# Fused layernorm, memory attention and SVD-expert attention kernel: split-bf16 scores, a two-slot PSUM ring and per-engine software pipelines

A Trainium2 kernel in raw Bass, reviewed for correctness before it was run.

## The reference

~~~python
import numpy as np
import jax
import jax.numpy as jnp
def _softmax(x, axis=-1):
    return jax.nn.softmax(x, axis=axis)
def _gelu(x):
    return jax.nn.gelu(x, approximate=True)
def _silu(x):
    return jax.nn.silu(x)
def _sigmoid(x):
    return jax.nn.sigmoid(x)
def _layernorm(x, axis=-1, eps=1e-05):
    m = jnp.mean(x, axis=axis, keepdims=True)
    v = jnp.var(x, axis=axis, keepdims=True)
    return (x - m) / jnp.sqrt(v + eps)
def _scatter_add(tgt, idx, src, axis=0):
    return tgt.at[idx].add(src)
def _segment_sum(src, seg, n):
    return jax.ops.segment_sum(src, seg, n)
kernel_name = 'mk_prb_d1_jaxref_r8_94a32c'
def setup_inputs(seed: int=0):
    np.random.seed(seed)
    _w = jnp.asarray
    def _L0_attn_setup():
        import jax, jax.numpy as jnp
        import numpy as np
        D_MODEL, N_QUERY, N_HEAD = (128, 2, 8)
        D_HEAD = D_MODEL // (N_QUERY * N_HEAD)
        KV = D_HEAD * N_HEAD
        def _reference_tuple_inner(x, Wq, Wk, Wv, memory, memory_norm, memory_weight):
            B, S, _ = x.shape
            QH = N_QUERY * N_HEAD
            scale = 1.0 / jnp.sqrt(jnp.float32(D_HEAD))
            q = x @ Wq
            k = x @ Wk
            v = x @ Wv
            q4 = q.reshape(B, S, QH, D_HEAD)
            k4 = jnp.repeat(k.reshape(B, S, N_HEAD, D_HEAD), N_QUERY, axis=2)
            v4 = jnp.repeat(v.reshape(B, S, N_HEAD, D_HEAD), N_QUERY, axis=2)
            scores = jnp.einsum('bsnd,btnd->bnst', q4, k4) * scale
            probs = jax.nn.softmax(scores, axis=-1)
            a_dot = jnp.einsum('bnst,btnd->bsnd', probs, v4)
            sigma_q = jax.nn.elu(q.reshape(B, S, N_QUERY, KV))
            num = sigma_q @ memory
            den = (sigma_q @ memory_norm)[..., None]
            a_mem = (num / den).reshape(B, S, QH, D_HEAD)
            sigma_k = jax.nn.elu(k)
            retrieved = sigma_k @ memory / (sigma_k @ memory_norm)[..., None]
            new_memory = memory + jnp.einsum('bsk,bsv->kv', sigma_k, v - retrieved)
            new_memory_norm = memory_norm + jnp.sum(sigma_k, axis=(0, 1))
            w = jax.nn.sigmoid(memory_weight)
            out = (a_dot * (1.0 - w) + a_mem * w).reshape(B, S, D_MODEL)
            return (out, new_memory, new_memory_norm)
        key = jax.random.key(seed)
        ks = jax.random.split(key, 6)
        B, S = (2, 256)
        x = jax.random.normal(ks[0], (B, S, D_MODEL), jnp.float32)
        Wq = jax.random.normal(ks[1], (D_MODEL, D_MODEL), jnp.float32) / np.sqrt(D_MODEL)
        Wk = jax.random.normal(ks[2], (D_MODEL, KV), jnp.float32) / np.sqrt(D_MODEL)
        Wv = jax.random.normal(ks[3], (D_MODEL, KV), jnp.float32) / np.sqrt(D_MODEL)
        memory = jax.random.normal(ks[4], (KV, KV), jnp.float32)
        memory_norm = jnp.ones((KV,), jnp.float32)
        memory_weight = jnp.ones((1,), jnp.float32)
        return {'x': x, 'Wq': Wq, 'Wk': Wk, 'Wv': Wv, 'memory': memory, 'memory_norm': memory_norm, 'memory_weight': memory_weight}
    _L0_attn_in = _L0_attn_setup()
    def _L0_ffn_setup():
        import jax, jax.numpy as jnp
        import numpy as np
        E, TOPK, R = (8, 2, 16)
        D, H, GH = (128, 16, 32)
        HD = D // H
        SCALE = HD ** (-0.5)
        def _svd_moe(x, Wm, U, S, V, b, idx, gates):
            main = jnp.einsum('bsd,od->bso', x, Wm)
            Ug, Sg, Vg = (U[idx], S[idx], V[idx])
            xv = jnp.einsum('bsd,bkrd->bksr', x, Vg)
            xvs = xv * Sg[:, :, None, :]
            eo = jnp.einsum('bksr,bkor->bkso', xvs, Ug)
            expert = jnp.einsum('bkso,bk->bso', eo, gates)
            return main + expert + b
        key = jax.random.key(seed)
        ks = jax.random.split(key, 32)
        B, S = (32, 257)
        inp = {'hidden_states': jax.random.normal(ks[0], (B, S, D), jnp.float32)}
        inp['gw1'] = jax.random.normal(ks[1], (GH, D), jnp.float32) * 0.02
        inp['gb1'] = jnp.zeros((GH,), jnp.float32)
        inp['gw2'] = jax.random.normal(ks[2], (E, GH), jnp.float32) * 0.02
        inp['gb2'] = jnp.zeros((E,), jnp.float32)
        i = 3
        for p in ('q', 'k', 'v', 'o'):
            inp[p + 'Wm'] = jax.random.normal(ks[i], (D, D), jnp.float32) * 0.02
            i += 1
            inp[p + 'U'] = jax.random.normal(ks[i], (E, D, R), jnp.float32) * 0.02
            i += 1
            inp[p + 'S'] = jax.random.normal(ks[i], (E, R), jnp.float32) * 0.1
            i += 1
            inp[p + 'V'] = jax.random.normal(ks[i], (E, R, D), jnp.float32) * 0.02
            i += 1
            inp[p + 'b'] = jnp.zeros((D,), jnp.float32)
        return inp
    _L0_ffn_in = _L0_ffn_setup()
    _d = {'L0_attn_x': _L0_attn_in['x'], 'L0_attn_Wq': _L0_attn_in['Wq'], 'L0_attn_Wk': _L0_attn_in['Wk'], 'L0_attn_Wv': _L0_attn_in['Wv'], 'L0_attn_memory': _L0_attn_in['memory'], 'L0_attn_memory_norm': _L0_attn_in['memory_norm'], 'L0_attn_memory_weight': _L0_attn_in['memory_weight'], 'L0_ffn_gw1': _L0_ffn_in['gw1'], 'L0_ffn_gb1': _L0_ffn_in['gb1'], 'L0_ffn_gw2': _L0_ffn_in['gw2'], 'L0_ffn_gb2': _L0_ffn_in['gb2'], 'L0_ffn_qWm': _L0_ffn_in['qWm'], 'L0_ffn_qU': _L0_ffn_in['qU'], 'L0_ffn_qS': _L0_ffn_in['qS'], 'L0_ffn_qV': _L0_ffn_in['qV'], 'L0_ffn_qb': _L0_ffn_in['qb'], 'L0_ffn_kWm': _L0_ffn_in['kWm'], 'L0_ffn_kU': _L0_ffn_in['kU'], 'L0_ffn_kS': _L0_ffn_in['kS'], 'L0_ffn_kV': _L0_ffn_in['kV'], 'L0_ffn_kb': _L0_ffn_in['kb'], 'L0_ffn_vWm': _L0_ffn_in['vWm'], 'L0_ffn_vU': _L0_ffn_in['vU'], 'L0_ffn_vS': _L0_ffn_in['vS'], 'L0_ffn_vV': _L0_ffn_in['vV'], 'L0_ffn_vb': _L0_ffn_in['vb'], 'L0_ffn_oWm': _L0_ffn_in['oWm'], 'L0_ffn_oU': _L0_ffn_in['oU'], 'L0_ffn_oS': _L0_ffn_in['oS'], 'L0_ffn_oV': _L0_ffn_in['oV'], 'L0_ffn_ob': _L0_ffn_in['ob']}
    _x0 = _d['L0_attn_x']
    _d['L0_attn_x'] = jax.random.normal(jax.random.fold_in(jax.random.key(seed), 1), (4, 1024, 128), dtype=_x0.dtype)
    del _x0
    return _d
def reference(L0_attn_x, L0_attn_Wq, L0_attn_Wk, L0_attn_Wv, L0_attn_memory, L0_attn_memory_norm, L0_attn_memory_weight, L0_ffn_gw1, L0_ffn_gb1, L0_ffn_gw2, L0_ffn_gb2, L0_ffn_qWm, L0_ffn_qU, L0_ffn_qS, L0_ffn_qV, L0_ffn_qb, L0_ffn_kWm, L0_ffn_kU, L0_ffn_kS, L0_ffn_kV, L0_ffn_kb, L0_ffn_vWm, L0_ffn_vU, L0_ffn_vS, L0_ffn_vV, L0_ffn_vb, L0_ffn_oWm, L0_ffn_oU, L0_ffn_oS, L0_ffn_oV, L0_ffn_ob):
    def _L0_attn_ref(x, Wq, Wk, Wv, memory, memory_norm, memory_weight):
        import jax, jax.numpy as jnp
        import numpy as np
        D_MODEL, N_QUERY, N_HEAD = (128, 2, 8)
        D_HEAD = D_MODEL // (N_QUERY * N_HEAD)
        KV = D_HEAD * N_HEAD
        def _reference_tuple_inner(x, Wq, Wk, Wv, memory, memory_norm, memory_weight):
            B, S, _ = x.shape
            QH = N_QUERY * N_HEAD
            scale = 1.0 / jnp.sqrt(jnp.float32(D_HEAD))
            q = x @ Wq
            k = x @ Wk
            v = x @ Wv
            q4 = q.reshape(B, S, QH, D_HEAD)
            k4 = jnp.repeat(k.reshape(B, S, N_HEAD, D_HEAD), N_QUERY, axis=2)
            v4 = jnp.repeat(v.reshape(B, S, N_HEAD, D_HEAD), N_QUERY, axis=2)
            scores = jnp.einsum('bsnd,btnd->bnst', q4, k4) * scale
            probs = jax.nn.softmax(scores, axis=-1)
            a_dot = jnp.einsum('bnst,btnd->bsnd', probs, v4)
            sigma_q = jax.nn.elu(q.reshape(B, S, N_QUERY, KV))
            num = sigma_q @ memory
            den = (sigma_q @ memory_norm)[..., None]
            a_mem = (num / den).reshape(B, S, QH, D_HEAD)
            sigma_k = jax.nn.elu(k)
            retrieved = sigma_k @ memory / (sigma_k @ memory_norm)[..., None]
            new_memory = memory + jnp.einsum('bsk,bsv->kv', sigma_k, v - retrieved)
            new_memory_norm = memory_norm + jnp.sum(sigma_k, axis=(0, 1))
            w = jax.nn.sigmoid(memory_weight)
            out = (a_dot * (1.0 - w) + a_mem * w).reshape(B, S, D_MODEL)
            return (out, new_memory, new_memory_norm)
        return _reference_tuple_inner(x, Wq, Wk, Wv, memory, memory_norm, memory_weight)[0]
    def _L0_ffn_ref(hidden_states, gw1, gb1, gw2, gb2, qWm, qU, qS, qV, qb, kWm, kU, kS, kV, kb, vWm, vU, vS, vV, vb, oWm, oU, oS, oV, ob):
        import jax, jax.numpy as jnp
        import numpy as np
        E, TOPK, R = (8, 2, 16)
        D, H, GH = (128, 16, 32)
        HD = D // H
        SCALE = HD ** (-0.5)
        def _svd_moe(x, Wm, U, S, V, b, idx, gates):
            main = jnp.einsum('bsd,od->bso', x, Wm)
            Ug, Sg, Vg = (U[idx], S[idx], V[idx])
            xv = jnp.einsum('bsd,bkrd->bksr', x, Vg)
            xvs = xv * Sg[:, :, None, :]
            eo = jnp.einsum('bksr,bkor->bkso', xvs, Ug)
            expert = jnp.einsum('bkso,bk->bso', eo, gates)
            return main + expert + b
        B, S, _ = hidden_states.shape
        pooled = hidden_states.mean(axis=1)
        h = jax.nn.relu(pooled @ gw1.T + gb1)
        logits = h @ gw2.T + gb2
        top_vals, top_idx = jax.lax.top_k(logits, TOPK)
        gates = jax.nn.softmax(top_vals, axis=-1)
        q = _svd_moe(hidden_states, qWm, qU, qS, qV, qb, top_idx, gates) * SCALE
        k = _svd_moe(hidden_states, kWm, kU, kS, kV, kb, top_idx, gates)
        v = _svd_moe(hidden_states, vWm, vU, vS, vV, vb, top_idx, gates)
        def shp(t):
            return t.reshape(B, S, H, HD).transpose(0, 2, 1, 3)
        q, k, v = (shp(q), shp(k), shp(v))
        attn = jax.nn.softmax(jnp.einsum('bhsd,bhtd->bhst', q, k), axis=-1)
        ctx = jnp.einsum('bhst,bhtd->bhsd', attn, v)
        ctx = ctx.transpose(0, 2, 1, 3).reshape(B, S, D)
        out = _svd_moe(ctx, oWm, oU, oS, oV, ob, top_idx, gates)
        return out
    x = L0_attn_x
    xn = _layernorm(x, axis=-1)
    x = x + _L0_attn_ref(xn, L0_attn_Wq, L0_attn_Wk, L0_attn_Wv, L0_attn_memory, L0_attn_memory_norm, L0_attn_memory_weight) + _L0_ffn_ref(xn, L0_ffn_gw1, L0_ffn_gb1, L0_ffn_gw2, L0_ffn_gb2, L0_ffn_qWm, L0_ffn_qU, L0_ffn_qS, L0_ffn_qV, L0_ffn_qb, L0_ffn_kWm, L0_ffn_kU, L0_ffn_kS, L0_ffn_kV, L0_ffn_kb, L0_ffn_vWm, L0_ffn_vU, L0_ffn_vS, L0_ffn_vV, L0_ffn_vb, L0_ffn_oWm, L0_ffn_oU, L0_ffn_oS, L0_ffn_oV, L0_ffn_ob)
    return x
_drawn_inputs = setup_inputs
def setup_inputs(seed=0):
    import zlib
    import numpy as np
    out = dict(_drawn_inputs(seed))
    spreads = {'L0_attn_memory_norm': (1.0, 0.2),
     'L0_ffn_gb1': (0.0, 2.0),
     'L0_ffn_gb2': (0.0, 0.8),
     'L0_ffn_qb': (0.0, 2.0),
     'L0_ffn_kb': (0.0, 2.0),
     'L0_ffn_vb': (0.0, 2.0),
     'L0_ffn_ob': (0.0, 2.0)}
    factors = {'L0_attn_Wk': 64.0,
     'L0_attn_Wv': 64.0,
     'L0_ffn_gw1': 64.0,
     'L0_ffn_gw2': 64.0,
     'L0_ffn_qWm': 8.0,
     'L0_ffn_qU': 8.0,
     'L0_ffn_qS': 8.0,
     'L0_ffn_qV': 8.0,
     'L0_ffn_kWm': 8.0,
     'L0_ffn_kU': 8.0,
     'L0_ffn_kS': 8.0,
     'L0_ffn_kV': 8.0,
     'L0_ffn_vWm': 8.0,
     'L0_ffn_vU': 29.547,
     'L0_ffn_vS': 29.948,
     'L0_ffn_vV': 28.057,
     'L0_ffn_oWm': 8.0,
     'L0_ffn_oU': 23.422,
     'L0_ffn_oS': 22.661,
     'L0_ffn_oV': 25.323}
    for name, (base, spread) in spreads.items():
        noise = np.random.default_rng([zlib.crc32(name.encode()), seed]).standard_normal(out[name].shape)
        drawn = base * np.exp(spread * noise) if base else spread * noise
        out[name] = jnp.asarray(drawn.astype(out[name].dtype))
    for name, factor in factors.items():
        out[name] = (out[name] * factor).astype(out[name].dtype)
    return out
~~~

## The kernel

A first version; none has passed the check yet.

The kernel normalises x, computes the expert gates, and folds each batch's gated low-rank experts into dense weights. It projects q, k and v for both attention branches. Each q and k is split into three bf16 parts, so that one 48-row bf16 matmul gives nearly fp32 scores. A lookahead pass finds row maxima, which enter the exponent matmul as two extra operand rows. A ones column in v gives the softmax sums, and a last phase mixes memory attention, dot attention, expert output and residual.

~~~python
import concourse.bass as bass
from concourse import mybir
from contextlib import ExitStack
FP32 = mybir.dt.float32
BF16 = mybir.dt.bfloat16
ALU = mybir.AluOpType
ACT = mybir.ActivationFunctionType
AX = mybir.AxisListType
def attention_mix_kernel(nc, x, w_attn, w_main, u_t, v_er, s_er, b_qkv, b_o, g_w1, g_b1, g_w2, g_b2,
                         mem_aug, mem_w, ident_in, before_in, out):
    B, S, D = x.shape
    E = g_w2.shape[1]
    GH = g_w1.shape[1]
    HD = 8
    NH = D // HD
    T = S // 128
    J = 4
    HG = NH // J
    NG = B * 2 * HG
    NU = 2 * NG
    HQ = S // 2
    ST = HQ // 128
    SCALE = float(HD) ** -0.5
    EPS = 1e-5
    PARTS = 3
    BLOCKS = 6
    KR = BLOCKS * HD
    KS = KR + 2
    Q_RUNS = [(0, 3, 0), (3, 2, 0), (5, 1, 0)]
    K_RUNS = [(0, 3, 0), (3, 2, 1), (5, 1, 2)]
    LOADS = 2 * (len(Q_RUNS) + len(K_RUNS))
    SHIFTS = 8
    WEIGHTS = 15
    q_parts = nc.dram_tensor("q_parts", (NG, J, PARTS, HD, S), BF16, kind="Internal").ap()
    k_parts = nc.dram_tensor("k_parts", (NG, J, PARTS, HD, S), BF16, kind="Internal").ap()
    ctx = ExitStack()
    with ctx:
        def sb(name, shape, dt=FP32, stack=ctx):
            return stack.enter_context(nc.sbuf_tensor(name, shape, dt))
        def sem(name):
            return ctx.enter_context(nc.semaphore(name))
        x_all = sb("x_all", [128, B * T, D])
        v_all = sb("v_all", [128, NG, T, J, HD + 1])
        wo_all = sb("wo_all", [128, B, D])
        w_a = sb("w_a", [128, 3, D])
        w_m = sb("w_m", [128, 4, D])
        u_sb = sb("u_sb", [128, 4, D])
        v_sb = sb("v_sb", [128, 4, D])
        s_sb = sb("s_sb", [128, 4])
        bias = sb("bias", [128, 3])
        ob_row = sb("ob_row", [128, D])
        gw1 = sb("gw1", [128, GH])
        gb1 = sb("gb1", [GH, 1])
        gw2 = sb("gw2", [GH, E])
        gb2 = sb("gb2", [B, E])
        mem_sb = sb("mem_sb", [128, 2 * (D // 2 + 1)])
        mw = sb("mw", [128, 4])
        ident = sb("ident", [128, 128])
        before = sb("before", [B, E, E])
        v_now = sb("v_now", [128, 2, T, J, 32])
        exp_q = sb("exp_q", [128, 2, 2, S], BF16)
        exp_k = sb("exp_k", [128, 2, 2, S], BF16)
        max_q = sb("max_q", [128, 2, 2, S], BF16)
        max_k = sb("max_k", [128, 2, 2, S], BF16)
        neg_max = sb("neg_max", [128, 2, 16])
        shift_hi = sb("shift_hi", [16, 2, 128], BF16)
        shift_lo = sb("shift_lo", [16, 2, 128], BF16)
        pv_sb = sb("pv_sb", [128, 2, HQ])
        sum_inv = sb("sum_inv", [128, 2, ST, J])
        psum = ctx.enter_context(nc.psum_tensor("psum", [128, 8 * 512], FP32))
        def bank(n, k=1):
            return psum[:, n * 512:(n + k) * 512]
        x_loaded = sem("x_loaded")
        w_loaded = sem("w_loaded")
        init_done = sem("init_done")
        stats_done = sem("stats_done")
        var_ready = sem("var_ready")
        std_ready = sem("std_ready")
        rstd_step = sem("rstd_step")
        xn_ready = sem("xn_ready")
        xt_ready = sem("xt_ready")
        xt_evac = sem("xt_evac")
        gate_pe = sem("gate_pe")
        gate_dve = sem("gate_dve")
        gate_act = sem("gate_act")
        ug_scaled = sem("ug_scaled")
        ug_ready = sem("ug_ready")
        weff_mm = sem("weff_mm")
        w_ready = sem("w_ready")
        xnow_ready = sem("xnow_ready")
        proj_ready = sem("proj_ready")
        full_ready = sem("full_ready")
        rest_ready = sem("rest_ready")
        mid_ready = sem("mid_ready")
        lo_ready = sem("lo_ready")
        stored = sem("stored")
        neg_ready = sem("neg_ready")
        tanh_ready = sem("tanh_ready")
        elu_step = sem("elu_step")
        elu_ready = sem("elu_ready")
        v_mm = sem("v_mm")
        v_evac = sem("v_evac")
        mem_mm = sem("mem_mm")
        mem_step = sem("mem_step")
        amem_ready = sem("amem_ready")
        x_step = sem("x_step")
        max_loaded = sem("max_loaded")
        exp_loaded = sem("exp_loaded")
        shift_loaded = sem("shift_loaded")
        v_staged = sem("v_staged")
        scores_ready = sem("scores_ready")
        exp_done = sem("exp_done")
        pv_done = sem("pv_done")
        pv_evac = sem("pv_evac")
        ring_full = sem("ring_full")
        ring_free = sem("ring_free")
        hi_done = sem("hi_done")
        inv_done = sem("inv_done")
        ctx_gathered = sem("ctx_gathered")
        ct_ready = sem("ct_ready")
        ct_evac = sem("ct_evac")
        moe_ready = sem("moe_ready")
        mix_ready = sem("mix_ready")
        out_ready = sem("out_ready")
        out_stored = sem("out_stored")
        prep = ExitStack()
        xnt_all = sb("xnt_all", [128, B, S], stack=prep)
        xnt = sb("xnt", [128, S], stack=prep)
        xn = sb("xn", [128, T, D], stack=prep)
        bn_st = sb("bn_st", [128, B * T, 6], stack=prep)
        bn_mv = sb("bn_mv", [128, B * T, 2], stack=prep)
        rstd = sb("rstd", [128, 4, B * T], stack=prep)
        pooled = sb("pooled", [128, 2 * B], stack=prep)
        pooled_b = sb("pooled_b", [128, B], stack=prep)
        gate_h = sb("gate_h", [GH, B], stack=prep)
        logits = sb("logits", [B, E], stack=prep)
        gate_s = sb("gate_s", [B, 8], stack=prep)
        above = sb("above", [B, E, E], stack=prep)
        ties = sb("ties", [B, E, E], stack=prep)
        rank = sb("rank", [B, E], stack=prep)
        gate_e = sb("gate_e", [B, E], stack=prep)
        gates = sb("gates", [B, E], stack=prep)
        gate_rep = sb("gate_rep", [B, E, 128 // E], stack=prep)
        gate_er = sb("gate_er", [128, B], stack=prep)
        gs = sb("gs", [128, 4], stack=prep)
        ug = sb("ug", [128, 4, D], stack=prep)
        w_now = sb("w_now", [128, 4, D], stack=prep)
        full = sb("full", [128, 4, S], stack=prep)
        rest = sb("rest", [128, 4, S], stack=prep)
        part_hi = sb("part_hi", [128, 4, S], BF16, stack=prep)
        part_mid = sb("part_mid", [128, 4, S], BF16, stack=prep)
        part_lo = sb("part_lo", [128, 4, S], BF16, stack=prep)
        elu_a = sb("elu_a", [128, S], stack=prep)
        elu_t = sb("elu_t", [128, S], stack=prep)
        elu_e = xn[:, :, :].rearrange("p t d -> p (t d)")
        a_mem = sb("a_mem", [128, T, 2, D // 2], stack=prep)
        mem_inv = sb("mem_inv", [128, 2, T, 2], stack=prep)
        prep.close()
        p_exp = sb("p_exp", [128, 2, J, HQ])
        ctx_all = sb("ctx_all", [128, NU, ST, J * HD])
        ctx_b = sb("ctx_b", [128, T, D])
        ctx_t = sb("ctx_t", [128, S])
        mixed = sb("mixed", [128, T, D])
        result = sb("result", [128, T, D])
        vm = bank(4, 4).rearrange("p (t n) -> p t n", t=T)
        LEAD = 2
        FIRST, LAST = -LEAD * T, NU * T
        PERIOD = 4 * T
        ROUNDS = (LAST - LEAD * T - T) // PERIOD
        LOOP_FROM = T
        LOOP_TO = LOOP_FROM + ROUNDS * PERIOD
        END = LAST + T
        def has_max(s):
            return 0 <= s // T + LEAD < NU
        def has_scores(s):
            return 0 <= s < LAST
        def has_pv(s):
            return 0 <= s - 1 < LAST
        def has_shift(s):
            return s % T == 2 and 0 <= s // T + 1 < NU
        def has_out(s):
            return s % T == 5 and 0 <= s // T - 1 < NU
        entry, entries_before, n = {}, {}, 0
        for s in range(FIRST, END):
            entries_before[s] = n
            for kind, here in (("shift", has_shift(s)), ("out", has_out(s)), ("max", has_max(s)),
                               ("max2", has_max(s))):
                if here:
                    entry[kind, s] = n
                    n += 1
        n_entries = n
        PER_ROUND = entries_before[LOOP_FROM + PERIOD] - entries_before[LOOP_FROM]
        def slot(e):
            return bank(2 + 2 * (e % 2), 2)
        def stream(eng, substep):
            for s in range(FIRST, LOOP_FROM):
                substep(s, lambda base, step: base)
            with eng.Fori(0, ROUNDS) as i:
                for s in range(LOOP_FROM, LOOP_FROM + PERIOD):
                    substep(s, lambda base, step: i * step + base)
            for s in range(LOOP_TO, END):
                substep(s, lambda base, step: base)
        def groups(eng, step_of_group):
            step_of_group(0, lambda base, step: base)
            rounds = (NG - 3) // 2
            with eng.Fori(0, rounds) as i:
                for g in (1, 2):
                    step_of_group(g, lambda base, step: i * step + base)
            for g in range(1 + 2 * rounds, NG):
                step_of_group(g, lambda base, step: base)
        def load_operand(eng, dst, slot_no, parts, group, runs, done):
            for h in range(2):
                rows = parts[group].rearrange("(p h) c d s -> h (c d) p s", h=2)[h]
                for block, count, part in runs:
                    at = 64 * h + HD * block
                    eng.dma_start(dst[at:at + HD * count, slot_no, :, :],
                                  rows[HD * part:HD * (part + count)]).then_inc(done, 16)
        block = ctx.enter_context(nc.Block())
        @block.sync
        def _(sp):
            for b in range(B):
                sp.dma_start(x_all[:, b * T:(b + 1) * T, :],
                             x[b].rearrange("(t p) d -> p t d", p=128)).then_inc(x_loaded, 16)
            with sp.Fori(0, B) as b:
                for k in range(4):
                    sp.wait_ge(lo_ready, b * 4 + (k + 1))
                    for c, part in enumerate((part_hi, part_mid, part_lo)):
                        dst, at = ((q_parts, c), (k_parts, PARTS - 1 - c))[k % 2]
                        sp.dma_start(
                            dst[bass.ds(b * (2 * HG) + (k // 2) * HG, HG), :, at, :, :]
                            .rearrange("g j d s -> (g j) d s"), part[:, k, :]).then_inc(stored, 16)
            sp.wait_ge(stored, 16 * PARTS * 4 * B)
            sp.wait_ge(init_done, 2)
            for g in range(2):
                load_operand(sp, max_q, g, q_parts, g, Q_RUNS, max_loaded)
                load_operand(sp, max_k, g, k_parts, g, K_RUNS, max_loaded)
                if g == 0:
                    load_operand(sp, exp_q, 0, q_parts, 0, Q_RUNS, exp_loaded)
                    load_operand(sp, exp_k, 0, k_parts, 0, K_RUNS, exp_loaded)
            def place_shift(unit, g, at):
                s = (unit - 1) * T + 2
                sp.wait_ge(ring_free, at(entry["shift", s] + 1, PER_ROUND))
                half = unit % 2
                for c, src in enumerate((shift_hi, shift_lo)):
                    for h in range(2):
                        row = 64 * h + KR + c
                        for p in range(2):
                            first = (2 * h + p) * ST
                            sp.dma_start(exp_q[row:row + 1, g % 2, p, half * HQ:(half + 1) * HQ],
                                         src[first:first + ST, half, :]).then_inc(shift_loaded, 16)
            place_shift(0, 0, lambda base, step: base)
            def group(g, at):
                if g + 1 < NG:
                    sp.wait_ge(scores_ready, at(8 * T * g + 1, 16 * T))
                    load_operand(sp, exp_q, (g + 1) % 2, q_parts, at(g + 1, 2), Q_RUNS, exp_loaded)
                    load_operand(sp, exp_k, (g + 1) % 2, k_parts, at(g + 1, 2), K_RUNS, exp_loaded)
                if g + 2 < NG:
                    sp.wait_ge(ring_full, at(entries_before[2 * T * g] + 1, PER_ROUND))
                    load_operand(sp, max_q, g % 2, q_parts, at(g + 2, 2), Q_RUNS, max_loaded)
                    load_operand(sp, max_k, g % 2, k_parts, at(g + 2, 2), K_RUNS, max_loaded)
                place_shift(2 * g + 1, g, at)
                if g + 1 < NG:
                    place_shift(2 * g + 2, g + 1, at)
            groups(sp, group)
            with sp.Fori(0, B) as b:
                sp.wait_ge(out_ready, b + 1)
                sp.dma_start(out[b].rearrange("(t p) d -> p t d", p=128), result[:, :, :]).then_inc(out_stored, 16)
            sp.wait_ge(out_stored, 16 * B)
        @block.gpsimd
        def _(pool):
            pool.memset(v_all[:, :, :, :, :], 1.0).then_inc(init_done, 1)
            pool.memset(v_now[:, :, :, :, :], 0.0).then_inc(init_done, 1)
            pool.wait_ge(w_loaded, 16 * WEIGHTS)
            with pool.Fori(0, B) as b:
                pool.wait_ge(xt_evac, 2 * B)
                pool.wait_ge(v_mm, b)
                pool.tensor_copy(xnt[:, :], xnt_all[:, b, :]).then_inc(xnow_ready, 1)
                for k in range(4):
                    pool.wait_ge(mid_ready, b * 4 + (k + 1))
                    pool.tensor_tensor(part_lo[:, k, :], rest[:, k, :], part_mid[:, k, :],
                                       ALU.subtract).then_inc(lo_ready, 1)
                am = a_mem[:, :, :, :].rearrange("p t a c -> p t (a c)")
                pool.wait_ge(amem_ready, b + 1)
                pool.tensor_tensor(am, am, ob_row[:, :].unsqueeze(1).to_broadcast([128, T, D]),
                                   ALU.add).then_inc(x_step, 1)
                here = x_all[:, bass.ds(b * T, T), :]
                pool.wait_ge(x_step, b * 2 + 1)
                pool.wait_ge(w_loaded, 16 * WEIGHTS)
                pool.tensor_tensor(here, here, am, ALU.add).then_inc(x_step, 1)
            def stage_v(g, at):
                pool.tensor_copy(v_now[:, g % 2, :, :, 0:HD + 1],
                                 v_all[:, at(g, 2), :, :, :]).then_inc(v_staged, 1)
            pool.wait_ge(v_evac, B)
            for g in range(2):
                stage_v(g, lambda base, step: base)
            with pool.Fori(0, (NG - 2) // 2) as i:
                for g in (2, 3):
                    pool.wait_ge(pv_done, i * (4 * T) + 2 * T * (g - 1))
                    stage_v(g, lambda base, step: i * step + base)
            with pool.Fori(0, B) as b:
                pool.wait_ge(mix_ready, b + 1)
                pool.wait_ge(x_step, 2 * B)
                pool.tensor_tensor(mixed[:, :, :], mixed[:, :, :], x_all[:, bass.ds(b * T, T), :],
                                   ALU.add).then_inc(x_step, 1)
        @block.scalar
        def _(act):
            weights = [(w_a[:, :, :], w_attn), (w_m[:, :, :], w_main), (u_sb[:, :, :], u_t), (v_sb[:, :, :], v_er),
                     (s_sb[:, :], s_er), (bias[:, :], b_qkv), (gw1[:, :], g_w1), (gb1[:, :], g_b1),
                     (gw2[:, :], g_w2), (mem_sb[:, :], mem_aug), (ident[:, :], ident_in),
                     (before[:, :, :], before_in), (ob_row[:, :], b_o.partition_broadcast(128)),
                     (gb2[:, :], g_b2.partition_broadcast(B)), (mw[:, 0:1], mem_w.partition_broadcast(128))]
            for dst, src in weights:
                act.dma_start(dst, src).then_inc(w_loaded, 16)
            act.wait_ge(var_ready, 1)
            nc.scalar.activation(rstd[:, 1, :], rstd[:, 0, :], ACT.Sqrt).then_inc(std_ready, 1)
            with act.Fori(0, B) as b:
                for h in range(2):
                    act.wait_ge(xt_ready, b * 2 + (h + 1))
                    nc.scalar.activation(xnt_all[:, b, h * HQ:(h + 1) * HQ], bank(h), ACT.Identity,
                                         accum_out=pooled[:, bass.ds(b * 2 + h, 1)]).then_inc(xt_evac, 1)
            act.wait_ge(gate_dve, 3)
            nc.scalar.activation(gate_e[:, :], logits[:, :], ACT.Exp, bias=gate_s[:, 0:1]).then_inc(gate_act, 1)
            act.wait_ge(w_loaded, 16 * WEIGHTS)
            nc.scalar.activation(mw[:, 1:2], mw[:, 0:1], ACT.Exp, scale=-1.0).then_inc(gate_act, 1)
            with act.Fori(0, B) as b:
                act.wait_ge(stored, b * (16 * PARTS * 4))
                act.wait_ge(elu_ready, b)
                act.wait_ge(rest_ready, b * 4)
                def evacuate(k):
                    act.wait_ge(proj_ready, b * 4 + (k + 1))
                    src = bank(2 * (k % 2), 2)
                    off = bias[:, k % 2:k % 2 + 1] if k >= 2 else 0.0
                    nc.scalar.activation(full[:, k, :], src, ACT.Identity, bias=off)
                    nc.scalar.activation(part_hi[:, k, :], src, ACT.Identity, bias=off).then_inc(full_ready, 1)
                evacuate(0)
                evacuate(1)
                act.wait_ge(full_ready, b * 4 + 1)
                act.wait_ge(mem_mm, b)
                nc.scalar.activation(elu_a[:, :], full[:, 0, :], ACT.Relu, scale=-1.0).then_inc(neg_ready, 1)
                act.wait_ge(neg_ready, b + 1)
                nc.scalar.activation(elu_t[:, :], elu_a[:, :], ACT.Tanh, scale=-0.5)
                nc.scalar.activation(elu_e, elu_a[:, :], ACT.Exp, scale=-1.0).then_inc(tanh_ready, 1)
                evacuate(2)
                evacuate(3)
                act.wait_ge(v_mm, b + 1)
                act.wait_ge(init_done, 1)
                for branch in range(2):
                    for hg in range(HG):
                        src = vm[:, :, (1 - branch) * D + hg * J * HD:(1 - branch) * D + (hg + 1) * J * HD]
                        last = nc.scalar.activation(
                            v_all[:, b * (2 * HG) + (branch * HG + hg), :, :, 0:HD],
                            src.rearrange("p t (j d) -> p t j d", j=J), ACT.Identity)
                last.then_inc(v_evac, 1)
            def substep(s, at):
                if has_scores(s):
                    if s >= 2:
                        act.wait_ge(pv_done, at(s - 1, PERIOD))
                    for m, j in enumerate((0, 2, 1, 3)):
                        n = J * s + m
                        act.wait_ge(scores_ready, at(n + 1, J * PERIOD))
                        nc.scalar.activation(p_exp[:, s % 2, j, :], bank(n % 2), ACT.Exp,
                                             scale=SCALE).then_inc(exp_done, 1)
                unit = s // T - 1
                if s % T == 0 and 0 <= unit < NU:
                    act.wait_ge(pv_done, at(s, PERIOD))
                    if unit >= 2:
                        act.wait_ge(ring_full, at(entry["out", (unit - 1) * T + 5] + 1, PER_ROUND))
                    nc.scalar.activation(pv_sb[:, unit % 2, :], bank(6 + unit % 2),
                                         ACT.Identity).then_inc(pv_evac, 1)
            stream(act, substep)
            act.wait_ge(ring_free, n_entries)
            with act.Fori(0, B) as b:
                act.wait_ge(ct_ready, b)
                for hg in range(HG):
                    last = nc.scalar.activation(
                        ctx_b[:, :, hg * J * HD:(hg + 1) * J * HD].rearrange("p (h t) c -> p h t c", h=2),
                        ctx_all[:, bass.ds(b * (4 * HG) + (2 * HG + 2 * hg), 2), :, :], ACT.Identity)
                last.then_inc(ctx_gathered, 1)
                act.wait_ge(ct_ready, b + 1)
                act.wait_ge(moe_ready, b)
                nc.scalar.activation(ctx_t[:, :], bank(0, 2), ACT.Identity, bias=bias[:, 2:3]).then_inc(ct_evac, 1)
        @block.tensor
        def _(pe):
            pe.wait_ge(w_loaded, 16 * WEIGHTS)
            with pe.Fori(0, B) as b:
                pe.wait_ge(xt_evac, b * 2)
                for h in range(2):
                    pe.wait_ge(xn_ready, b * 2 + (h + 1))
                    for t in range(ST):
                        last = nc.tensor.transpose(bank(h)[:, t * 128:(t + 1) * 128], xn[:, h * ST + t, :],
                                                   ident[:, :])
                    last.then_inc(xt_ready, 1)
            pe.wait_ge(gate_dve, 1)
            nc.tensor.matmul(bank(2)[0:GH, 0:B], gw1[:, :], pooled_b[:, :], start=True, stop=True).then_inc(gate_pe, 1)
            pe.wait_ge(gate_dve, 2)
            nc.tensor.matmul(bank(3)[0:B, 0:E], gate_h[:, :], gw2[:, :], start=True, stop=True).then_inc(gate_pe, 1)
            pe.wait_ge(gate_dve, 4)
            nc.tensor.matmul(bank(2)[:, 0:B], gate_rep[:, :, :].rearrange("b e r -> b (e r)"), ident[0:B, 0:B],
                             start=True, stop=True).then_inc(gate_pe, 1)
            pe.wait_ge(gate_dve, 5)
            with pe.Fori(0, B) as b:
                pe.wait_ge(ug_ready, b + 1)
                pe.wait_ge(amem_ready, b)
                for w in range(4):
                    last = nc.tensor.matmul(bank(4)[:, w * D:(w + 1) * D], v_sb[:, w, :], ug[:, w, :],
                                            start=True, stop=True)
                last.then_inc(weff_mm, 1)
                pe.wait_ge(xnow_ready, b + 1)
                pe.wait_ge(full_ready, b * 4)
                def project(k, w):
                    if k >= 2:
                        pe.wait_ge(full_ready, b * 4 + (k - 1))
                    for h in range(2):
                        last = nc.tensor.matmul(bank(2 * (k % 2) + h), w, xnt[:, h * HQ:(h + 1) * HQ],
                                                start=True, stop=True)
                    last.then_inc(proj_ready, 1)
                project(0, w_a[:, 0, :])
                project(1, w_a[:, 1, :])
                pe.wait_ge(w_ready, b + 1)
                project(2, w_now[:, 0, :])
                project(3, w_now[:, 1, :])
                for t in range(T):
                    last = nc.tensor.matmul(vm[:, t, :], xnt[:, t * 128:(t + 1) * 128],
                                            w_now[:, 2:4, :].rearrange("p w o -> p (w o)"), start=True, stop=True)
                last.then_inc(v_mm, 1)
                pe.wait_ge(elu_ready, b + 1)
                pe.wait_ge(v_evac, b + 1)
                for t in range(T):
                    last = nc.tensor.matmul(vm[:, t, 0:mem_sb.shape[1]], elu_a[:, t * 128:(t + 1) * 128], mem_sb[:, :],
                                            start=True, stop=True)
                last.then_inc(mem_mm, 1)
            pe.wait_ge(amem_ready, B)
            pe.wait_ge(full_ready, 4 * B)
            def claim(e, at):
                if e >= 2:
                    pe.wait_ge(ring_free, at(e - 1, PER_ROUND))
            def substep(s, at):
                unit, kt = s // T, s % T
                if has_shift(s):
                    e = entry["shift", s]
                    claim(e, at)
                    pe.wait_ge(ring_free, at(entry["max2", unit * T - 1] + 1, PER_ROUND))
                    nc.tensor.matmul(slot(e)[0:16, 0:128], neg_max[:, (unit + 1) % 2, :], ident[:, :],
                                     start=True, stop=True).then_inc(ring_full, 1)
                if has_out(s):
                    e = entry["out", s]
                    claim(e, at)
                    pe.wait_ge(pv_evac, at(unit, 4))
                    for t in range(ST):
                        last = nc.tensor.transpose(slot(e)[:, t * 128:(t + 1) * 128],
                                                   pv_sb[:, (unit - 1) % 2, t * 128:(t + 1) * 128], ident[:, :])
                    last.then_inc(ring_full, 1)
                def max_half(h, c):
                    e = entry["max" if h else "max2", s]
                    mu = unit + LEAD
                    mg, half, p, t = mu // 2, mu % 2, kt // ST, kt % ST
                    if c == 0:
                        claim(e, at)
                        if mu % 2 == 0 and kt == 0 and h:
                            pe.wait_ge(max_loaded, at(16 * LOADS * max(mg + 1, 2), 32 * LOADS))
                    r = 64 * h
                    q0 = half * HQ + t * 128
                    mm = nc.tensor.matmul(slot(e)[:, c * HQ:(c + 1) * HQ],
                                          max_q[r:r + KR, mg % 2, p, q0:q0 + 128],
                                          max_k[r:r + KR, mg % 2, p, c * HQ:(c + 1) * HQ], start=True, stop=True)
                    if c == 1:
                        mm.then_inc(ring_full, 1)
                def scores(m, j):
                    n = J * s + m
                    if n >= 2:
                        pe.wait_ge(exp_done, at(n - 1, J * PERIOD))
                    g, half = unit // 2, unit % 2
                    if kt == 0 and m == 0:
                        if half == 0:
                            pe.wait_ge(exp_loaded, at(16 * LOADS * (g + 1), 32 * LOADS))
                        pe.wait_ge(shift_loaded, at(16 * SHIFTS * (unit + 1), 64 * SHIFTS))
                    r, p = 64 * (j % 2), j // 2
                    nc.tensor.matmul(bank(n % 2), exp_k[r:r + KS, g % 2, p, kt * 128:(kt + 1) * 128],
                                     exp_q[r:r + KS, g % 2, p, half * HQ:(half + 1) * HQ],
                                     start=True, stop=True).then_inc(scores_ready, 1)
                def pv():
                    q = s - 1
                    u, t = q // T, q % T
                    pe.wait_ge(exp_done, at(J * s, J * PERIOD))
                    if t == 0:
                        if u >= 2:
                            pe.wait_ge(pv_evac, at(u - 1, 4))
                        if u % 2 == 0:
                            pe.wait_ge(v_staged, at(u // 2 + 1, 2))
                    for j in range(J):
                        last = nc.tensor.matmul(bank(6 + u % 2)[32 * j:32 * j + 32, :],
                                                v_now[:, (u // 2) % 2, t, j, :], p_exp[:, q % 2, j, :],
                                                start=(t == 0), stop=(t == T - 1))
                    last.then_inc(pv_done, 1)
                if has_scores(s):
                    scores(0, 0)
                if has_max(s):
                    max_half(1, 0)
                if has_scores(s):
                    scores(1, 2)
                if has_max(s):
                    max_half(1, 1)
                if has_pv(s):
                    pv()
                if has_scores(s):
                    scores(2, 1)
                if has_max(s):
                    max_half(0, 0)
                if has_scores(s):
                    scores(3, 3)
                if has_max(s):
                    max_half(0, 1)
            stream(pe, substep)
            pe.wait_ge(ring_free, n_entries)
            pe.wait_ge(exp_done, J * LAST)
            with pe.Fori(0, B) as b:
                pe.wait_ge(ctx_gathered, b + 1)
                pe.wait_ge(ct_evac, b)
                for t in range(T):
                    last = nc.tensor.transpose(bank(t // 4)[:, (t % 4) * 128:(t % 4 + 1) * 128], ctx_b[:, t, :],
                                               ident[:, :])
                last.then_inc(ct_ready, 1)
                pe.wait_ge(ct_evac, b + 1)
                pe.wait_ge(out_ready, b)
                for t in range(T):
                    last = nc.tensor.matmul(bank(2 + t // 4)[:, (t % 4) * 128:(t % 4 + 1) * 128],
                                            ctx_t[:, t * 128:(t + 1) * 128], wo_all[:, b, :], start=True, stop=True)
                last.then_inc(moe_ready, 1)
        @block.vector
        def _(dve):
            for r in (32, 96):
                nc.vector.memset(exp_k[r:r + 32, :, :, :], 1.0)
            dve.wait_ge(x_loaded, 16 * B)
            with dve.Fori(0, B) as b:
                for t in range(T):
                    last = nc.vector.bn_stats(bn_st[:, b * T + t, :], x_all[:, b * T + t, :])
                last.then_inc(stats_done, 1)
            dve.wait_ge(stats_done, B)
            for t in range(B * T):
                last = nc.vector.bn_aggr(bn_mv[:, t, :], bn_st[:, t, :])
            last.then_inc(stats_done, 1)
            dve.wait_ge(stats_done, B + 1)
            nc.vector.tensor_scalar(rstd[:, 0, :], bn_mv[:, :, 1], EPS, None, ALU.add).then_inc(var_ready, 1)
            dve.wait_ge(std_ready, 1)
            nc.vector.reciprocal(rstd[:, 2, :], rstd[:, 1, :]).then_inc(rstd_step, 1)
            dve.wait_ge(rstd_step, 1)
            nc.vector.tensor_tensor(rstd[:, 3, :], rstd[:, 2, :], rstd[:, 2, :], ALU.mult).then_inc(rstd_step, 1)
            dve.wait_ge(rstd_step, 2)
            nc.vector.tensor_tensor(rstd[:, 1, :], rstd[:, 3, :], rstd[:, 0, :], ALU.mult).then_inc(rstd_step, 1)
            dve.wait_ge(rstd_step, 3)
            nc.vector.tensor_scalar(rstd[:, 3, :], rstd[:, 1, :], -0.5, 1.5, ALU.mult, ALU.add).then_inc(rstd_step, 1)
            dve.wait_ge(rstd_step, 4)
            nc.vector.tensor_tensor(rstd[:, 0, :], rstd[:, 2, :], rstd[:, 3, :], ALU.mult).then_inc(rstd_step, 1)
            dve.wait_ge(rstd_step, 5)
            with dve.Fori(0, B) as b:
                dve.wait_ge(xt_ready, b * 2)
                for t in range(T):
                    last = nc.vector.tensor_scalar(xn[:, t, :], x_all[:, b * T + t, :], bn_mv[:, b * T + t, 0:1],
                                                   rstd[:, 0, bass.ds(b * T + t, 1)], ALU.subtract, ALU.mult)
                    if t % ST == ST - 1:
                        last.then_inc(xn_ready, 1)
            steps = [0]
            def link(ins):
                steps[0] += 1
                ins.then_inc(rstd_step, 1)
                dve.wait_ge(rstd_step, 5 + steps[0])
            dve.wait_ge(xt_evac, 2 * B)
            pool_v = pooled[:, :].rearrange("p (b h) -> p b h", h=2)
            link(nc.vector.tensor_tensor(pooled_b[:, :], pool_v[:, :, 0], pool_v[:, :, 1], ALU.add))
            nc.vector.tensor_scalar(pooled_b[:, :], pooled_b[:, :], 1.0 / S, None, ALU.mult).then_inc(gate_dve, 1)
            dve.wait_ge(w_loaded, 16 * WEIGHTS)
            dve.wait_ge(gate_pe, 1)
            nc.vector.tensor_scalar(gate_h[:, :], bank(2)[0:GH, 0:B], gb1[:, 0:1], 0.0, ALU.add,
                                    ALU.max).then_inc(gate_dve, 1)
            dve.wait_ge(gate_pe, 2)
            link(nc.vector.tensor_tensor(logits[:, :], bank(3)[0:B, 0:E], gb2[:, :], ALU.add))
            nc.vector.tensor_reduce(gate_s[:, 0:1], logits[:, :], AX.X, ALU.max, negate=True).then_inc(gate_dve, 1)
            other = logits[:, :].unsqueeze(1).to_broadcast([B, E, E])
            own = logits[:, :].unsqueeze(2).to_broadcast([B, E, E])
            link(nc.vector.tensor_tensor(above[:, :, :], other, own, ALU.is_gt))
            link(nc.vector.tensor_tensor(ties[:, :, :], other, own, ALU.is_equal))
            link(nc.vector.tensor_tensor(ties[:, :, :], ties[:, :, :], before[:, :, :], ALU.mult))
            link(nc.vector.tensor_tensor(above[:, :, :], above[:, :, :], ties[:, :, :], ALU.add))
            link(nc.vector.tensor_reduce(rank[:, :], above[:, :, :], AX.X, ALU.add))
            link(nc.vector.tensor_scalar(rank[:, :], rank[:, :], 2.0, None, ALU.is_lt))
            dve.wait_ge(gate_act, 1)
            link(nc.vector.tensor_tensor(gates[:, :], gate_e[:, :], rank[:, :], ALU.mult))
            link(nc.vector.tensor_reduce(gate_s[:, 1:2], gates[:, :], AX.X, ALU.add))
            link(nc.vector.reciprocal(gate_s[:, 2:3], gate_s[:, 1:2]))
            link(nc.vector.tensor_scalar(gates[:, :], gates[:, :], gate_s[:, 2:3], None, ALU.mult))
            nc.vector.tensor_copy(gate_rep[:, :, :], gates[:, :].unsqueeze(2).to_broadcast([B, E, 128 // E]))\
                .then_inc(gate_dve, 1)
            dve.wait_ge(gate_act, 2)
            link(nc.vector.tensor_scalar(mw[:, 1:2], mw[:, 1:2], 1.0, None, ALU.add))
            link(nc.vector.reciprocal(mw[:, 2:3], mw[:, 1:2]))
            link(nc.vector.tensor_scalar(mw[:, 3:4], mw[:, 2:3], -1.0, 1.0, ALU.mult, ALU.add))
            dve.wait_ge(gate_pe, 3)
            link(nc.vector.tensor_copy(gate_er[:, :], bank(2)[:, 0:B]))
            nc.vector.tensor_copy(w_now[:, 3, :], w_a[:, 2, :]).then_inc(gate_dve, 1)
            with dve.Fori(0, B) as b:
                nc.vector.tensor_scalar(gs[:, :], s_sb[:, :], gate_er[:, bass.ds(b, 1)], None,
                                        ALU.mult).then_inc(ug_scaled, 1)
                dve.wait_ge(ug_scaled, b + 1)
                for w in range(4):
                    last = nc.vector.tensor_scalar(ug[:, w, :], u_sb[:, w, :], gs[:, w:w + 1], None, ALU.mult)
                last.then_inc(ug_ready, 1)
                dve.wait_ge(weff_mm, b + 1)
                dve.wait_ge(v_mm, b)
                nc.vector.tensor_tensor(wo_all[:, b, :], bank(4)[:, 3 * D:4 * D], w_m[:, 3, :], ALU.add)
                nc.vector.tensor_tensor(w_now[:, 0:3, :], bank(4)[:, 0:3 * D].rearrange("p (w o) -> p w o", w=3),
                                        w_m[:, 0:3, :], ALU.add).then_inc(w_ready, 1)
                def split(k):
                    dve.wait_ge(full_ready, b * 4 + (k + 1))
                    nc.vector.tensor_tensor(rest[:, k, :], full[:, k, :], part_hi[:, k, :],
                                            ALU.subtract).then_inc(rest_ready, 1)
                    dve.wait_ge(rest_ready, b * 4 + (k + 1))
                    nc.vector.tensor_copy(part_mid[:, k, :], rest[:, k, :]).then_inc(mid_ready, 1)
                dve.wait_ge(lo_ready, b * 4)
                dve.wait_ge(stored, b * (16 * PARTS * 4))
                split(0)
                split(1)
                dve.wait_ge(tanh_ready, b + 1)
                nc.vector.scalar_tensor_tensor(elu_t[:, :], elu_e, 1.0, elu_t[:, :], ALU.add,
                                               ALU.mult).then_inc(elu_step, 1)
                dve.wait_ge(elu_step, b + 1)
                nc.vector.scalar_tensor_tensor(elu_a[:, :], full[:, 0, :], 0.0, elu_t[:, :], ALU.max,
                                               ALU.add).then_inc(elu_ready, 1)
                split(2)
                split(3)
                dve.wait_ge(mem_mm, b + 1)
                dve.wait_ge(x_step, b * 2)
                num = vm[:, :, 0:mem_sb.shape[1]].rearrange("p t (a c) -> p t a c", a=2)
                nc.vector.reciprocal(mem_inv[:, 0, :, :], num[:, :, :, D // 2]).then_inc(mem_step, 1)
                dve.wait_ge(mem_step, b * 2 + 1)
                nc.vector.tensor_scalar(mem_inv[:, 1, :, :], mem_inv[:, 0, :, :], mw[:, 2:3], None,
                                        ALU.mult).then_inc(mem_step, 1)
                dve.wait_ge(mem_step, b * 2 + 2)
                nc.vector.tensor_tensor(a_mem[:, :, :, :], num[:, :, :, 0:D // 2],
                                        mem_inv[:, 1, :, :].unsqueeze(3).to_broadcast([128, T, 2, D // 2]),
                                        ALU.mult).then_inc(amem_ready, 1)
            dve.wait_ge(x_step, 2 * B)
            dve.wait_ge(stored, 16 * PARTS * 4 * B)
            def substep(s, at):
                unit = s // T
                if has_shift(s):
                    e, u = entry["shift", s], unit + 1
                    dve.wait_ge(ring_full, at(e + 1, PER_ROUND))
                    if u >= 2:
                        dve.wait_ge(shift_loaded, at(16 * SHIFTS * (u - 1), 64 * SHIFTS))
                    nc.vector.tensor_copy(shift_hi[:, u % 2, :], slot(e)[0:16, 0:128]).then_inc(hi_done, 1)
                    dve.wait_ge(hi_done, at(u + 1, 4))
                    nc.vector.tensor_tensor(shift_lo[:, u % 2, :], slot(e)[0:16, 0:128], shift_hi[:, u % 2, :],
                                            ALU.subtract).then_inc(ring_free, 1)
                if has_out(s):
                    e, u = entry["out", s], unit - 1
                    dve.wait_ge(ring_full, at(e + 1, PER_ROUND))
                    heads = slot(e)[:, 0:HQ].rearrange("p (t j c) -> p t j c", t=ST, j=J)
                    nc.vector.reciprocal(sum_inv[:, u % 2, :, :], heads[:, :, :, HD]).then_inc(inv_done, 1)
                    dve.wait_ge(inv_done, at(u + 1, 4))
                    nc.vector.tensor_tensor(
                        ctx_all[:, at(u, 4), :, :].rearrange("p t (j d) -> p t j d", j=J),
                        heads[:, :, :, 0:HD],
                        sum_inv[:, u % 2, :, :].unsqueeze(3).to_broadcast([128, ST, J, HD]),
                        ALU.mult).then_inc(ring_free, 1)
                if has_max(s):
                    for h, kind in ((1, "max"), (0, "max2")):
                        e = entry[kind, s]
                        col = 8 * h + s % T
                        dve.wait_ge(ring_full, at(e + 1, PER_ROUND))
                        nc.vector.tensor_reduce(neg_max[:, (unit + LEAD) % 2, col:col + 1], slot(e), AX.X, ALU.max,
                                                negate=True).then_inc(ring_free, 1)
            stream(dve, substep)
            dve.wait_ge(ring_free, n_entries)
            with dve.Fori(0, B) as b:
                dve.wait_ge(out_ready, b)
                for hg in range(HG):
                    last = nc.vector.tensor_scalar(
                        mixed[:, :, hg * J * HD:(hg + 1) * J * HD].rearrange("p (h t) c -> p h t c", h=2),
                        ctx_all[:, bass.ds(b * (4 * HG) + 2 * hg, 2), :, :], mw[:, 3:4], None, ALU.mult)
                last.then_inc(mix_ready, 1)
                dve.wait_ge(moe_ready, b + 1)
                dve.wait_ge(x_step, b + (2 * B + 1))
                dve.wait_ge(out_stored, b * 16)
                nc.vector.tensor_tensor(result[:, :, :], bank(2, 2).rearrange("p (t d) -> p t d", t=T),
                                        mixed[:, :, :], ALU.add).then_inc(out_ready, 1)
def kernel(**inputs):
    import numpy as np
    import concourse.bacc as bacc
    from concourse.bass_utils import run_bass_kernel_spmd as run
    a = {k.replace("L0_", ""): np.ascontiguousarray(v) for k, v in inputs.items()}
    ws = ("q", "k", "v", "o")
    E, D, R = a["ffn_qU"].shape
    kv = a["attn_Wk"].shape[1]
    hd = 8
    def twice(w):
        return np.repeat(w.reshape(D, kv // hd, hd), 2, axis=1).reshape(D, D)
    mem = np.zeros((D, 2 * (kv + 1)), np.float32)
    for i in range(2):
        mem[i * kv:(i + 1) * kv, i * (kv + 1):i * (kv + 1) + kv] = a["attn_memory"]
        mem[i * kv:(i + 1) * kv, i * (kv + 1) + kv] = a["attn_memory_norm"]
    B = a["attn_x"].shape[0]
    arrays = {
        "x": a["attn_x"],
        "w_attn": np.stack([a["attn_Wq"], twice(a["attn_Wk"]), twice(a["attn_Wv"])], axis=1),
        "w_main": np.stack([a[f"ffn_{w}Wm"].T for w in ws], axis=1),
        "u_t": np.stack([a[f"ffn_{w}U"].transpose(0, 2, 1).reshape(E * R, D) for w in ws], axis=1),
        "v_er": np.stack([a[f"ffn_{w}V"].reshape(E * R, D) for w in ws], axis=1),
        "s_er": np.stack([a[f"ffn_{w}S"].reshape(E * R) for w in ws], axis=1),
        "b_qkv": np.stack([a[f"ffn_{w}b"] for w in ("q", "k", "v")], axis=1),
        "b_o": a["ffn_ob"],
        "g_w1": a["ffn_gw1"].T,
        "g_b1": a["ffn_gb1"].reshape(-1, 1),
        "g_w2": a["ffn_gw2"].T,
        "g_b2": a["ffn_gb2"],
        "mem_aug": mem,
        "mem_w": a["attn_memory_weight"],
        "ident_in": np.eye(128, dtype=np.float32),
        "before_in": np.ascontiguousarray(np.broadcast_to(np.tri(E, k=-1, dtype=np.float32), (B, E, E))),
    }
    nc = bacc.Bacc("TRN2", target_bir_lowering=False, num_devices=1)
    maps, args = {}, []
    for name, v in arrays.items():
        v = np.ascontiguousarray(v)
        maps[f"in_{name}"] = v
        args.append(nc.dram_tensor(f"in_{name}", v.shape, mybir.dt.from_np(v.dtype), kind="ExternalInput").ap())
    out = nc.dram_tensor("out_0", a["attn_x"].shape, mybir.dt.float32, kind="ExternalOutput").ap()
    attention_mix_kernel(nc, *args, out)
    r = run(nc, [maps], core_ids=[0])
    return r.results[0]["out_0"]
~~~

## The check

The check is the build for the chip, then a run in the instruction-level simulator with its race detector on. The run must end, and the outputs must be finite and agree with the reference within bounds. The ways it can end:

A. it passes
B. a data race: two accesses to the same memory (SBUF, PSUM or DRAM) that nothing orders, a PSUM bank conflict among them
C. a semaphore race: a wait that different increments can meet, or an increment or clear that is not ordered with a wait and can change what the wait sees
D. deadlock or hang: instructions wait on each other for ever, whether the build finds the cycle, the simulator stops, or the run times out
E. NaN or inf turns up in an output or on the way
F. wrong values: finite, but they differ from the reference by more than the check allows
G. a read of memory that was never written or still holds another tile's data, or an access out of bounds
H. the build refuses the kernel: no space, an operand or instruction that the hardware rules do not allow, or a check of the builder such as low-precision accumulation
I. the chip stops the program with an error

## The review, before the run

Sizes: B=4, T=8, NG=32 groups, NU=64 units, 512 score steps. The stream loop covers s=8..487 in 15 rounds of 32 steps, with PER_ROUND = 64+4+4 = 72 entries.

**SBUF space.** The persistent tensors sum to 111,352 bytes per partition and the `prep` stack to 101,248. The total is 212,600 against about 212,992 usable (the Trainium skill, "SBUF — State Buffer"). Padding each tensor to 32 bytes adds 168, which still fits; padding to 64 would not. The later `p_exp`..`result` need only 65,536.

**Reuse of prep memory.** `p_exp` lies over `xnt_all`. ACT reaches it through `scores_ready`, `exp_loaded`, `stored` and `lo_ready`, all after the pool copy. `ctx_all`, `mixed` and `result` lie over `xnt`..`part_hi`. DVE first waits `x_step` 2B, `stored` 768 and `mem_mm` B. Safe.

**Guards evaluated once inside the rolled loop.** Two guards are false at first-round positions, so later rounds get no wait there.
- `if u >= 2: pe.wait_ge(pv_evac...` is absent at s=9, so units 5, 9, ... lack it. For unit 5 (s=41), the out step at s=37 already waited `pv_evac` >= 4, so bank 7 is free.
- `if unit >= 2` before the `pv_sb` write is absent for units 4 and 5 modulo the round. ACT has waited `pv_done` >= 8(u+1). PE reaches that after the transposes of unit u-2 at step 8(u-1)+5, and PE completes in order.

Both are covered.

**Ring (banks 2-5).** PE and DVE visit shift, out, max, max2 in the same order. `claim` waits `ring_free` >= e-1. PER_ROUND is even, so `e % 2` holds across rounds. `entry["max2", unit*T-1]` at s=7 is 72 below its s=39 twin, so the stride is right.

**Operand loads.** Group g+1 of `exp_*` is issued after `scores_ready` 64g+1, so group g-1 has been read and the wait for group g has passed. Group g+2 of `max_*` follows the first ring entry of step 16g. Groups 0 and 1 share a count, which `max(mg + 1, 2)` covers. There are 12 DMAs per group and 8 shift DMAs per unit, and the waits match. PE passes the `shift_loaded` wait for unit u before it issues the shift matmul for u+1, so no wait can be met by a later unit's increments.

**Scores, p_exp, PV.** Banks 0/1 are guarded by `exp_done` n-1, `p_exp` by `pv_done` s-1, and `v_now` by `pv_done` 16(g-1). The four heads accumulate in separate quadrants, so `start` clears only its own.

**Prep loop.** `xnt` waits `v_mm`; `full`, `part_*` and `rest` wait `stored`, `rest_ready` and `lo_ready`; bank 4 waits `w_ready` and then `amem_ready`; `a_mem` waits `x_step` 2b. `elu_e` over `xn` starts after all transposes. Same-engine read-after-write has waits throughout. No cycle was found, and the sp order issues the operand loads one group ahead of PE's need.

**Layouts.** Q blocks hi, mid, lo, hi, mid, hi meet K blocks lo, mid, hi, mid, hi, hi, which gives the six intended products. Column 8h+4p+t matches `first = (2 * h + p) * ST`. Rows 48/49 and 112/113 of `exp_k` stay 1.0 from the memset, which is ordered before the loads through `mid_ready`. The top-2 rank, block-diagonal memory and v bias added after softmax agree with the reference.

**Numerics.** The shift's rounding is common to a row and cancels in the softmax. `(exp(-a)+1)*tanh(-a/2)` equals exp(-a)-1. A few small memory denominators amplify fp32 error, but both sides are fp32.

**Tail.** Banks 0-3, `ctx_t`, `mixed` and `result` are each handed over by `ct_evac`, `moe_ready`, `out_ready` and `out_stored`.

**Least trust.** The build: 392 bytes of raw SBUF slack, and DMAs whose two sides differ in shape but not in element count, `[1,512]` from `[4,128]` and `(16,8,S)` from `[128,S]`.

Chances: A 66%, B 5%, C 2%, D 3%, E 2%, F 6%, G 2%, H 13%, I 1%.

Forecast: A

## The result

The version passed the check.

## Why

The check reports a pass and no ablation is shown, so the points below come from tracing the code. The sizes used are B=4, T=8, NG=32, NU=64.

**Guards decided once, inside a rolled loop.** `stream` traces steps 8 to 39 once and runs them for 15 rounds, so a Python `if` there holds for every round.
- In `pv()`, `if u >= 2` is false at s=9, so unit 5 (s=41) has no wait of its own. Unit 3 must have left bank 7, which needs `pv_evac` at 4. PE already waited for that at s=37, in the "out" step: `pe.wait_ge(pv_evac, at(unit, 4))`.
- On ACT, `if unit >= 2` is false at s=8 and s=16. `act.wait_ge(pv_done, at(s, PERIOD))` stands in for it. For unit u it needs 8(u+1), which PE reaches only after transposing unit u-2 at step 8(u-1)+5.

Had the out transposes been placed a unit later, the wait at s=37 would be for `pv_evac` at 3 and would not cover unit 5. The transposes of unit u-2, then at step 8u+5, would still come before the step 8(u+1) that ACT waits for.

**The two-slot ring.** PE and DVE take their numbers from one `entry` table, and `claim` waits `at(e - 1, PER_ROUND)`, which means entry e-2 is released. PER_ROUND is 64+4+4=72. An odd count would put two neighbouring entries in the same slot at the loop's back edge, where that wait is one release short.

**DMA counts shared by several batches.** A wait is sound if no later batch is in flight when it is tested.
- `exp_loaded`: group g+1 is issued after `scores_ready` reaches 64g+1, so PE has passed the wait for group g.
- `max_loaded`: group g+2 is issued after the first ring entry of step 16g, and that entry sits behind PE's wait for group g+1. Groups 0 and 1 are issued without such a gap. `max(mg + 1, 2)` makes group 0 wait for both, so parts of group 1 cannot fill its count.
- `shift_loaded`: unit u+1's shift matmul comes at step 8u+2, after the wait at step 8u.

**Buffers loaded again.** `max_q[g%2]` is last read at step 16g-1, before the entry that frees it. `exp_q` and `exp_k` of group g-1 are fully read once the first score of group g completes. `v_now` waits for `pv_done` at 16(g-1).

**Memory shared with prep.** `p_exp` covers exactly `xnt_all`. Its last reader is Pool's copy, counted by `xnow_ready`, on which PE waits before it can reach any score. `ctx_all` covers `xnt` through about the first 1,280 bytes of `rest`. DVE waits `x_step` 2B, `stored` 768 and, earlier, `mem_mm` B.

**Initialised rows and columns.** `exp_k` rows 48, 49, 112 and 113 keep the 1.0 of the DVE memset, because the loads end at row 48 of each half. `v_all`'s ninth column keeps Pool's 1.0, because ACT writes only `0:HD`. Without the first memset the score matmul would read unwritten memory, which the simulator fills with NaN.

**Values.** Q rows hi, mid, lo, hi, mid, hi meet K rows lo, mid, hi, mid, hi, hi, which are the six largest products. The shift's bf16 error is the same for every key of a query and cancels in the quotient. The four PV heads use `start` in separate quadrants of one bank.

**Not settled.** The margin against the bounds is not shown, least of all where `sigma_q @ memory_norm` is near zero. The allocator's alignment is not shown either: the sums leave about 392 bytes on the skill's figure. No wait was removed in a run to show that it is needed (not run).

## On a chip

The Trainium skill's "ScalarE: Activation LUTs" reports errors of up to 165 ULP for `Exp` on the chip, measured over inputs in [1,2). Every softmax weight, the gates and the elu depend on that function, and whether the simulator models the tables is not shown, so the margin on a chip is open. Nothing shown covers a run on a chip.

## The review in hindsight

The forecast was right. The step that decided it was to treat `if u >= 2` and `if unit >= 2` as fixed for all rounds, name the units that get no wait (5 and 9; 4 and 5), and then find another wait that covers each. The argument that no later unit's increments can meet the `shift_loaded` wait is the other strong step.

There are two real gaps. "A few small memory denominators amplify fp32 error, but both sides are fp32" closes a numeric doubt without a number: two fp32 computations can differ widely where `den` is near zero, and only the run closed it.

The reuse paragraph names `ctx_all`, `mixed` and `result` but not `ctx_b` and `ctx_t`, which ACT writes over `rest` (prep bytes from about 47,900 to 64,300; `ctx_b` starts at 49,152). These are ordered too. ACT waits `act.wait_ge(ring_free, n_entries)`, and DVE starts that count only after `dve.wait_ge(x_step, 2 * B)`, which follows Pool's last read of `rest`.

The 13% on a refused build rested on thin SBUF space, which the review had already added up correctly, and on DMAs whose two sides differ in shape; the build accepted both.

## What to carry to other kernels

When a software pipeline is rolled into a hardware loop, list every Python condition in the body: it keeps its first-round value, so find for each false one the wait that covers the later rounds. Check that the number of ring entries per round is a multiple of the slot count. When several DMA batches share a semaphore, show that the next batch is issued only after a wait for the previous one, the consumer's or the issuer's own, has passed, or wait for both together; the Trainium skill's "DMA: Bandwidth & Descriptors" explains how early completions of a later DMA can otherwise fill the count.
